# A change to a kernel

A Trainium2 kernel in raw Bass. Each change is traced through the code before it is run; then its result is given, and at the end why.

## The inputs

From the reference program:

~~~python
kernel_name = 'mk_conv_seq_d2_conv_nhwc512_r4_3c9ce2'
~~~

The reference program's inputs, by name, type and shape:

~~~text
x: float32 [4, 32, 32, 128]
L0_conv_attn_mask: float32 [16, 64, 64]
L0_conv_norm1_g: float32 [128]
L0_conv_norm1_b: float32 [128]
L0_conv_qkv_w: float32 [384, 128]
L0_conv_qkv_b: float32 [384]
L0_conv_proj_w: float32 [128, 128]
L0_conv_proj_b: float32 [128]
L0_conv_norm2_g: float32 [128]
L0_conv_norm2_b: float32 [128]
L0_conv_fc1_w: float32 [1024, 128]
L0_conv_fc1_b: float32 [1024]
L0_conv_fc2_w: float32 [128, 512]
L0_conv_fc2_b: float32 [128]
L1_conv_Wq: float32 [128, 16]
L1_conv_bq: float32 [16]
L1_conv_Wk: float32 [128, 16]
L1_conv_bk: float32 [16]
L1_conv_Wv: float32 [128, 128]
L1_conv_bv: float32 [128]
L1_conv_gamma: float32 [1]
~~~

## The kernel

This version passes the check below. Parts that the changes do not touch are left out, as marked.

~~~python
from contextlib import ExitStack
import concourse.bass as bass
import numpy as np
from concourse import mybir
F32 = mybir.dt.float32
F16 = mybir.dt.float16
BF16 = mybir.dt.bfloat16
ALU = mybir.AluOpType
ACT = mybir.ActivationFunctionType
AX = mybir.AxisListType
B, H, W, DIM = 4, 32, 32, 128
WIN, SHIFT = 8, 4
HEADS, HD = 16, 8
NWIN = (H // WIN) * (W // WIN)
WTOK = WIN * WIN
PAIRS = NWIN * B // 2
TOK = B * H * W
CHUNK = 512
CHUNKS = TOK // CHUNK
TPC = CHUNK // 128
HIDDEN = 4 * DIM
HBLK = HIDDEN // 128
CQK = DIM // 8
NB = H * W
BT = NB // 128
# ... lines 26 to 31 stand in the diff
def at(start, size):
    return bass.ds(start, size)
def build(nc, t):
    ctx = ExitStack()
    with ctx:
        def sb(name, shape, dt=F32):
            return ctx.enter_context(nc.sbuf_tensor(name, shape, dt))
        def sem(name):
            return ctx.enter_context(nc.semaphore(name))
        qkv_w = sb("qkv_w", [128, 3 * DIM])
        qkv_b = sb("qkv_b", [33, 3 * DIM])
        g1b1 = sb("g1b1", [128, 4])
        w_scaled = sb("w_scaled", [128, 2 * HIDDEN])
        qkv_w16 = sb("qkv_w16", [128, 2, 3 * DIM], F16)
        qkv_b16 = sb("qkv_b16", [33, 3 * DIM], F16)
        sel33 = sb("sel33", [33, 128], F16)
        rope = sb("rope", [128, 2, 2, HD])
        ident = sb("ident", [128, 128])
        ident16 = sb("ident16", [128, 128], F16)
        identb = sb("identb", [128, 128], BF16)
        proj_w = sb("proj_w", [64, 2, DIM])
        proj_b = sb("proj_b", [128, DIM])
        fc1_w = sb("fc1_w", [128, 2 * HIDDEN])
        fc1_w16 = sb("fc1_w16", [128, 2, 2 * HIDDEN], F16)
        fc1_b = sb("fc1_b", [128, 2 * HBLK])
        fc1_bias = sb("fc1_bias", [128, 2 * HBLK])
        fc2_w = sb("fc2_w", [128, HBLK, DIM])
        fc2_ws = sb("fc2_ws", [128, HBLK, DIM])
        cols = sb("cols", [128, 4])
        fg_w = sb("fg_w", [128, 2, 64])
        fg_b = sb("fg_b", [64, 4])
        wv = sb("wv", [128, DIM])
        ln_const = sb("ln_const", [128, 3, TPC])
        ones = sb("ones", [128, 128])
# ... lines 66 to 69 left out
        x_all = sb("x_all", [128, PAIRS, DIM])
        a_all = sb("a_all", [128, PAIRS, 2, HP, HD])
        until_mlp = ExitStack()
        xn_all = until_mlp.enter_context(nc.sbuf_tensor("xn_all", [128, PAIRS, 2, 128], F16))
        v_hi = until_mlp.enter_context(nc.sbuf_tensor("v_hi", [128, 2, HP, 2, 2, HD + 1], F16))
        v_lo = until_mlp.enter_context(nc.sbuf_tensor("v_lo", [128, 2, HP, 2, 2, HD + 1], F16))
        ps = ctx.enter_context(nc.psum_tensor("ps", [128, 8, 512], F32))
        loaded = sem("loaded")
        x_loaded = [sem(f"x_loaded{c}") for c in range(CHUNKS)]
# ... lines 79 to 114 left out
        def wait(eng, s, value):
            if not isinstance(value, int) or value > 0:
                eng.wait_ge(s, value)
        N_LOADS = 20
        with ExitStack() as st:
            def tmp(name, shape, dt=F32):
                return st.enter_context(nc.sbuf_tensor(name, shape, dt))
# ... lines 122 to 131 left out
            with nc.Block() as block:
                @block.sync
                def _(sp):
                    for c in range(CHUNKS):
                        sp.dma_start(x_all[:, TPC * c:TPC * c + TPC, :],
                                     t["x"][:, TPC * c:TPC * c + TPC, :]).then_inc(x_loaded[c], 16)
                        if c == 0:
                            for dst, name in ((qkv_w, "qkv_w"), (qkv_b, "qkv_b"), (g1b1, "g1b1"), (ident16, "ident16"),
                                              (ident, "ident"), (sel33, "sel33")):
                                sp.dma_start(dst[:], t[name]).then_inc(loaded, 16)
                    for dst, name in ((rope, "rope"), (mask_f, "mask"), (identb, "identb"), (proj_w, "proj_w"),
# ... lines 143 to 145 left out
                        sp.dma_start(dst[:], t[name]).then_inc(loaded, 16)
                @block.vector
                def _(dve):
# ... lines 149 to 157 left out
                    def ready(c):
                        dve.wait_ge(ln_turned, c + 1)
                        dve.tensor_copy(xn_all[:, TPC * c:TPC * c + TPC].rearrange("p t s q -> p (t s q)"),
                                        ps[:, c % 2, :].bitcast(F16)).then_inc(ln_ready, 1)
# ... lines 162 to 181 left out
                    dve.tensor_copy(qkv_w16[:, 0, :], w_scaled[:, 0:3 * DIM]).then_inc(prep_dve, 1)
# ... lines 183 to 205 left out
                    dve.tensor_tensor(fc1_bias[:], ps[:, 3, 0:2 * HBLK], fc1_b[:], ALU.add).then_inc(prep_dve, 1)
# ... lines 207 to 209 left out
                    dve.tensor_scalar(fc2_ws[:], fc2_w[:], 1.0 / WSCALE, None, ALU.mult).then_inc(prep_dve, 1)
# ... lines 211 to 213 left out
                    dve.tensor_tensor(mrest[:], m, mask16[:, 0], ALU.subtract).then_inc(prep_dve, 1)
# ... lines 215 to 217 left out
                    dve.tensor_tensor(mask16[:, 2], mrest[:], mask16[:, 1], ALU.subtract).then_inc(prep_dve, 1)
# ... lines 219 to 252 left out
                def _(act):
                    for c in range(CHUNKS):
# ... lines 255 to 258 left out
                        act.activation(xh[:, c % 2, :], xn[:, c % 2, :], ACT.Copy).then_inc(ln_hi, 1)
# ... lines 260 to 277 left out
        with ExitStack() as st:
            def tmp(name, shape, dt=F32):
                return st.enter_context(nc.sbuf_tensor(name, shape, dt))
# ... lines 281 to 288 left out
            mx = tmp("mx", [128, 2, HEADS])
# ... lines 290 to 302 left out
            def steps(eng, body):
                for n in range(FIRST, LOOP_FROM):
                    body(n, n // 2, n % 2)
                with eng.Fori(LOOP_FROM // 2, LOOP_TO // 2) as it:
                    for u in range(2):
                        body(it * 2 + u, it, u)
                for n in range(LOOP_TO, LAST + 1):
                    body(n, n // 2, n % 2)
            def valid(n, lag):
                return not isinstance(n, int) or 0 <= n - lag < PAIRS
            def turned_keys(copy, u, groups):
                for j in groups:
                    rows = slice(ROWS * j, ROWS * j + ROWS)
                    last = copy(k_t[rows, u, j], t1_ps[rows, 1])
                return last
            with nc.Block() as block:
                @block.tensor
                def _(pe):
                    pe.wait_ge(ln_ready, CHUNKS)
# ... lines 322 to 324 left out
                    def project(out, i, cols):
# ... lines 326 to 328 left out
                        return pe.matmul(out, sel33[:], qkv_b16[:, cols], start=False, stop=True,
                                         skip_group_check=True)
# ... lines 331 to 347 left out
                    def body(n, it, u, parts):
# ... lines 349 to 395 left out
                def _(dve):
# ... lines 397 to 401 left out
                    def body(n, it, u):
# ... lines 403 to 411 left out
                        if valid(n, 0):
# ... lines 413 to 418 left out
                            dve.tensor_scalar(hi, mx[:, u, :], -1.0 / MSCALE, None, ALU.mult).then_inc(mhi_done, 1)
                            dve.wait_ge(mhi_done, n + 1)
                            dve.scalar_tensor_tensor(out=lo, in0=mx[:, u, :], scalar=-1.0 / MSCALE, in1=hi,
                                                     op0=ALU.mult, op1=ALU.subtract).then_inc(mlo_done, 1)
                        if valid(n, 2):
                            dve.wait_ge(vhi_done, n - 1)
                            for e in range(2):
                                rows = slice(64 * e, 64 * e + 64)
# ... lines 427 to 434 left out
                        if valid(n, 3):
                            i = n - 3
                            dve.wait_ge(pv_done, n - 2)
                            for r in range(2):
                                rows = slice(64 * r, 64 * r + 64)
# ... lines 440 to 442 left out
                            for r in range(2):
                                rows = slice(64 * r, 64 * r + 64)
# ... lines 445 to 451 left out
                def _(act):
# ... lines 453 to 456 left out
                    def body(n, it, u):
                        v = 1 - u
                        if valid(n, 1):
                            act.wait_ge(st_done, n)
                            wait(act, plo_done, n - 2)
                            act.activation(e_buf[:, v], ps[:, ST_BANK:ST_BANK + 2, :].rearrange("p b (h q) -> p (b h) q", h=8),
                                           ACT.Exp).then_inc(exp_done, 1)
                        if valid(n, -1):
                            act.wait_ge(qt_ready, n + 2)
                            turned_keys(copy, v, (2, 3)).then_inc(ka_ready, 1)
                        if valid(n, 0):
                            act.wait_ge(t2_done, n + 1)
                            copy(q_t2[:, u], t2_ps).then_inc(q2_ready, 1)
                        if valid(n, 1):
                            act.wait_ge(v_done, n)
                            wait(act, pv_done, n - 2)
                            for e in range(2):
                                rows = slice(64 * e, 64 * e + 64)
                                last = copy(v_hi[rows, v, :, e, :, 0:HD],
                                            v_ps[rows, :].rearrange("p (h r d) -> p h r d", r=2, d=HD))
                            last.then_inc(vhi_done, 1)
                        if valid(n, -2):
                            act.wait_ge(r_done, n + 3)
                            copy(q_rows[:, u, :, 0:16].rearrange("p h (r d) -> p h r d", r=2),
                                 rot[:, u, 0].unsqueeze(2).broadcast_to([128, HEADS, 2, HD]))
                            copy(k_rows[:, u].rearrange("p h (r d) -> p h r d", d=HD)[:, :, 0:3:2, :],
                                 rot[:, u, 1].unsqueeze(2).broadcast_to([128, HEADS, 2, HD])).then_inc(hi_done, 1)
                        if valid(n, 1):
                            act.wait_ge(exp_done, n)
                            wait(act, pv_done, n - 2)
                            copy(p_hi[:, v], e_buf[:, v]).then_inc(phi_done, 1)
                    steps(act, body)
                @block.gpsimd
                def _(pool):
                    pool.wait_ge(rows_set, 4)
                    def body(n, it, u):
                        v = 1 - u
                        if valid(n, -1):
                            pool.wait_ge(hi_done, n + 2)
                            pool.tensor_tensor(q_rows[:, v, :, 16:24], rot[:, v, 0], q_rows[:, v, :, 0:8], ALU.subtract)
                            pool.memset(q_rows[:, v, :, MAXROW:MAXROW + 2], 0.0)
                            pool.tensor_tensor(k_rows[:, v, :, 8:16], rot[:, v, 1], k_rows[:, v, :, 0:8], ALU.subtract)\
                                .then_inc(lo_done, 1)
                        if valid(n, -2):
                            pool.wait_ge(rope_done, n + 3)
                            wait(pool, hi_done, n + 1)
                            pool.tensor_tensor(
                                rot[:, u].rearrange("p a h (s d) -> p (a h) s d", s=2),
                                ta[:, u].rearrange("p a h (s d) -> p (a h) s d", s=2),
                                tb[:, u].rearrange("p a h (s d) -> p (a h) s d", s=2)[:, :, ::-1, :], ALU.add)\
                                .then_inc(r_done, 1)
                        if valid(n, 2):
                            pool.wait_ge(phi_done, n - 1)
                            pool.tensor_tensor(p_lo[:, u], e_buf[:, u], p_hi[:, u], ALU.subtract).then_inc(plo_done, 1)
                    steps(pool, body)
        until_mlp.close()
        x2_all = sb("x2_all", [128, B, NWIN, WTOK])
# ... lines 514 to 534 left out
        x2_done = sem("x2_done")
        with ExitStack() as st:
            def tmp(name, shape, dt=F32):
                return st.enter_context(nc.sbuf_tensor(name, shape, dt))
# ... lines 539 to 555 left out
            def steps(eng, body):
                body(0, 0, True, False)
                body(1, 1, True, True)
                with eng.Fori(1, CHUNKS // 2) as it:
                    for u in range(2):
                        body(it * 2 + u, u, True, True)
                body(CHUNKS, 0, False, True)
            with nc.Block() as block:
                @block.gpsimd
                def _(pool):
                    pool.wait_ge(norm_done, PAIRS)
                    def body(c, u, front, back):
                        if not front:
                            return
                        wait(pool, a_turned, c - 1)
                        pool.tensor_copy(a_s[:, u].rearrange("p t e d -> p (t e d)"),
                                         a_all[:, at(c * TPC, TPC)].rearrange("p t e h d -> p (t e h d)"))\
                            .then_inc(a_ready, 1)
                        wait(pool, x1_ready, c - 1)
                        pool.tensor_tensor(xb[:, u], x_all[:, at(c * TPC, TPC)],
                                           proj_b[:].unsqueeze(1).broadcast_to([128, TPC, DIM]), ALU.add).then_inc(xb_ready, 1)
                        pool.wait_ge(l2_stats, c * 2 + 2)
                        wait(pool, l2_norm, c - 1)
                        pool.tensor_tensor(veps[:, u, :], mv[:, u, :, 1], ln_const[:, 1, :], ALU.add).then_inc(l2_pool, 1)
                        pool.tensor_tensor(nmean[:, u, :], mv[:, u, :, 0], ln_const[:, 2, :], ALU.mult).then_inc(l2_pool, 1)
                        pool.wait_ge(l2_pool, c * 3 + 2)
                        pool.tensor_tensor(rstd[:, u, :], veps[:, u, :], ln_const[:, 0, :], ALU.pow).then_inc(l2_pool, 1)
                        pool.wait_ge(l2_pool, c * 3 + 3)
                        pool.tensor_tensor(nmr[:, u, :], nmean[:, u, :], rstd[:, u, :], ALU.mult).then_inc(l2_rstd, 1)
                        pool.wait_ge(l2_hi, c + 1)
                        wait(pool, l2_turned, c - 1)
                        pool.tensor_tensor(yl[:, u, :], yn[:, u, :], yh[:, u, :], ALU.subtract).then_inc(l2_lo, 1)
                    steps(pool, body)
                @block.tensor
                def _(pe):
                    pe.wait_ge(norm_done, PAIRS)
                    def fc1(c, u, k, bank, done):
# ... lines 593 to 595 left out
                        last.then_inc(done, 1)
                    def fc2(c, k):
                        pe.wait_ge(h_done, c * HBLK + k + 1)
                        pe.matmul(ps[:, 7, :], fc2_ws[:, k, :], hid[:, k % 2, :], start=(k == 0), stop=False,
                                  skip_group_check=True).then_inc(h_used, 1)
                    def body(c, u, front, back):
                        if front:
                            pe.wait_ge(a_ready, c + 1)
                            wait(pe, at_act, c)
                            wait(pe, at_dve, c)
                            for k in range(2 * TPC):
                                last = pe.matmul(ps[0:64, k // 4, 128 * (k % 4):128 * (k % 4) + 128],
                                                 a_s[:, u, k // 2, k % 2, :], ident[:], start=(k % 4 == 0), stop=True,
                                                 skip_group_check=True)
                            last.then_inc(a_turned, 1)
                        if back:
                            b = c - 1
                            v = 1 - u
                            for k in range(HBLK):
                                if k == 0:
                                    pe.wait_ge(l2_ready, b + 1)
                                wait(pe, silu_done, b * HBLK + (k - 1) if not isinstance(b, int) or b * HBLK + k > 1 else 0)
                                fc1(b, v, HBLK + k, 3 + 2 * (k % 2), gate_done)
                                wait(pe, h_done, b * HBLK + (k - 1) if not isinstance(b, int) or b * HBLK + k > 1 else 0)
                                fc1(b, v, k, 4 + 2 * (k % 2), up_done)
                                if k == 1:
                                    wait(pe, x2_done, b)
                                if k >= 1:
                                    fc2(b, k - 1)
                        if front:
                            pe.wait_ge(at_act, c + 1)
                            pe.wait_ge(at_dve, c + 1)
                            wait(pe, l2_ready, c)
                            for k in range(TPC):
                                for r in range(2):
                                    last = pe.matmul(ps[:, 2, 128 * k:128 * k + 128],
                                                     a_t[:, u, r, 2 * k:2 * k + 2, :],
                                                     proj_w[:, r, :], start=(k == 0 and r == 0), stop=(r == 1),
                                                     skip_group_check=True)
# ... lines 635 to 652 left out
                def _(dve):
                    def body(c, u, front, back):
                        if front:
                            dve.wait_ge(a_turned, c + 1)
                            wait(dve, prj_done, c - 1)
                            dve.tensor_copy(a_t[:, u, :, 0:TPC, :], ps[0:64, 0, :].rearrange("p (k r q) -> p r k q", r=2, q=64))\
                                .then_inc(at_dve, 1)
                        if back:
                            b = c - 1
                            for k in range(HBLK):
                                dve.wait_ge(up_done, b * HBLK + k + 1)
                                dve.wait_ge(silu_done, b * HBLK + k + 1)
                                if k >= 2 or not isinstance(b, int) or b > 0:
                                    dve.wait_ge(h_used, b * HBLK + k - 1)
                                dve.scalar_tensor_tensor(out=hid[:, k % 2, :], in0=ps[:, 4 + 2 * (k % 2), :],
                                                         scalar=fc1_bias[:, k:k + 1], in1=sg[:, k % 2, :], op0=ALU.add,
                                                         op1=ALU.mult).then_inc(h_done, 1)
                        if front:
                            dve.wait_ge(prj_done, c + 1)
                            dve.wait_ge(xb_ready, c + 1)
                            wait(dve, mlp_done, c - 1)
                            dve.tensor_tensor(x1[:, u].rearrange("p t q -> p (t q)"), ps[:, 2, :],
                                              xb[:, u].rearrange("p t q -> p (t q)"), ALU.add).then_inc(x1_ready, 1)
                            dve.wait_ge(x1_ready, c + 1)
                            wait(dve, l2_rstd, c - 1)
# ... lines 678 to 686 left out
                            wait(dve, l2_lo, c - 1)
                            for k in range(TPC):
                                last = dve.tensor_scalar(yn[:, u, 128 * k:128 * k + 128], x1[:, u, k, :],
                                                         rstd[:, u, k:k + 1], nmr[:, u, k:k + 1], ALU.mult, ALU.add)
                            last.then_inc(l2_norm, 1)
                            dve.wait_ge(l2_turned, c + 1)
                            dve.tensor_copy(y_t[:, u].rearrange("p s q -> p (s q)"), ps[:, 2, :].bitcast(F16))\
                                .then_inc(l2_ready, 1)
                    steps(dve, body)
                @block.scalar
                def _(act):
                    def body(c, u, front, back):
                        if front:
                            act.wait_ge(a_turned, c + 1)
                            wait(act, prj_done, c - 1)
                            act.activation(a_t[:, u, :, TPC:2 * TPC, :],
                                           ps[0:64, 1, :].rearrange("p (k r q) -> p r k q", r=2, q=64), ACT.Copy).then_inc(at_act, 1)
                        if back:
                            b = c - 1
                            for k in range(HBLK):
                                act.wait_ge(gate_done, b * HBLK + k + 1)
                                if k >= 2 or not isinstance(b, int) or b > 0:
                                    act.wait_ge(h_done, b * HBLK + k - 1)
                                act.activation(sg[:, k % 2, :], ps[:, 3 + 2 * (k % 2), :], ACT.Silu,
                                               bias=fc1_bias[:, HBLK + k:HBLK + k + 1], scale=1.0 / WSCALE)\
                                    .then_inc(silu_done, 1)
                        if front:
                            act.wait_ge(l2_norm, c + 1)
                            wait(act, l2_turned, c - 1)
                            act.activation(yh[:, u, :], yn[:, u, :], ACT.Copy).then_inc(l2_hi, 1)
                        if back:
                            b = c - 1
                            act.wait_ge(mlp_done, b + 1)
                            act.activation(x2_all[:, :, at(b * 2, 2), :],
                                           ps[:, 7, :].rearrange("p (w b q) -> p b w q", w=2, b=B),
# ... lines 722 to 909 stand in the diff
    pos = np.arange(WIN, dtype=np.float32)
    ang = pos[:, None] * inv
    rows = np.broadcast_to(ang[:, None, :], (WIN, WIN, d1)).reshape(WTOK, d1)
    cols = np.broadcast_to(ang[None, :, :], (WIN, WIN, d1)).reshape(WTOK, d1)
    a = np.concatenate([rows, cols], 1).astype(np.float32)
    cos, sin = np.cos(a), np.sin(a)
    c = np.concatenate([cos, cos], 1)
    s = np.concatenate([sin, -sin], 1)
    table = np.stack([c, s]) / WSCALE
    both = np.stack([table * HD ** -0.5, table], 2)
    both = np.concatenate([both, both], 1)
    return np.ascontiguousarray(both.transpose(1, 0, 2, 3)).astype(np.float32)
def kernel(**inputs):
    import concourse.bacc as bacc
    from concourse.bass_utils import run_bass_kernel_spmd
    def a(name):
        return np.asarray(inputs[name])
    def L0(name):
        return a("L0_conv_" + name)
    def L1(name):
        return a("L1_conv_" + name)
    x = np.roll(a("x"), (-SHIFT, -SHIFT), (1, 2))
    nh, nw = H // WIN, W // WIN
    x = x.reshape(B, nh, WIN, nw, WIN, DIM).transpose(1, 3, 0, 2, 4, 5).reshape(PAIRS, 2 * WTOK, DIM)
    ch = np.arange(DIM).reshape(HP, 2, HD).transpose(1, 0, 2).reshape(DIM)
    qkv_w, qkv_b = L0("qkv_w"), L0("qkv_b")
    proj = L0("proj_w")[:, ch].T.reshape(2, 64, DIM).transpose(1, 0, 2)
    mask = L0("attn_mask")
    both = np.stack([mask.transpose(1, 0, 2), mask.transpose(2, 0, 1)], 1)
    fc1_b = L0("fc1_b").reshape(2 * HBLK, 128).T
    zero = np.zeros(DIM, np.float32)
# ... lines 941 to 944 left out
    data = {
        "x": x.transpose(1, 0, 2),
        "qkv_w": qkv_w.T,
        "qkv_b": np.broadcast_to(qkv_b, (33, 3 * DIM)),
        "g1b1": np.stack([L0("norm1_g"), L0("norm1_b"), L0("norm2_g"), L0("norm2_b")], 1),
        "ident16": np.eye(128, dtype=np.float16),
        "ident": np.eye(128, dtype=np.float32),
# ... lines 952 to 956 left out
        "proj_b": np.broadcast_to(L0("proj_b"), (128, DIM)),
        "fc1_w": L0("fc1_w").T,
        "fc1_b": fc1_b,
        "fc2_w": L0("fc2_w").T.reshape(HBLK, 128, DIM).transpose(1, 0, 2),
        "cols": np.stack([L0("fc2_b"), np.broadcast_to(L1("gamma"), (DIM,)), L1("bv"), zero], 1),
        "fg_w": np.stack([np.tile(L1("Wq"), (1, 4)), np.tile(L1("Wk"), (1, 4))], 1),
        "fg_b": np.stack([np.tile(L1("bq"), 4), np.tile(L1("bk"), 4), lo_f, lo_g], 1),
        "wv": L1("Wv"),
        "ln_const": np.broadcast_to(np.array([-0.5, EPS, -1], np.float32)[:, None], (128, 3, TPC)),
# ... lines 966 to 978 left out
~~~

## The check

Each version is built for the chip and then run in the instruction-level simulator with its race detector on. The run must end, and the outputs must be finite and agree with the reference within bounds. A version can fail by a data race, a semaphore race, a deadlock, NaN or inf, wrong values, a read of memory that it has not written, or a refusal by the build. The simulator fills memory that was never written with NaN and refuses most reads of bytes that still belong to an earlier tile.

## Change 1, to the kernel above

~~~diff
--- before.py
+++ after.py
@@ -26,6 +26,7 @@
 EPS = 1e-5
 WSCALE = 64.0
 MSCALE = 256.0
+RSCALE = 1024.0
 ROWS = 32
 HP = HEADS // 2
 MAXROW = 3 * HD
@@ -722,188 +723,251 @@
                                            ACT.Identity, bias=cols[:, 0:1], scale=1.0).then_inc(x2_done, 1)
                     steps(act, body)
         xs_ready = sem("xs_ready")
+        xg_done = sem("xg_done")
         fg_done = sem("fg_done")
-        fg_f32 = sem("fg_f32")
         fg_hi = sem("fg_hi")
         fg_ready = sem("fg_ready")
         v4_done = sem("v4_done")
-        v_ready = sem("v_ready")
+        v4_ready = sem("v4_ready")
         s4_done = sem("s4_done")
         max4_done = sem("max4_done")
+        mh_tmp = sem("mh_tmp")
+        mh_ready = sem("mh_ready")
         mt_done = sem("mt_done")
-        mrow_tmp = sem("mrow_tmp")
         mrow_ready = sem("mrow_ready")
         st4_done = sem("st4_done")
         exp4_done = sem("exp4_done")
         sum_done = sem("sum_done")
         pv4_done = sem("pv4_done")
         den_done = sem("den_done")
-        rden_done = sem("rden_done")
-        scaled_done = sem("scaled_done")
+        o_raw_ready = sem("o_raw_ready")
+        rec4_done = sem("rec4_done")
+        r_turned = sem("r_turned")
+        div_done = sem("div_done")
         o_ready = sem("o_ready")
         stored = [sem(f"stored{u}") for u in range(2)]
         pads_set = sem("pads_set")
-        KR = 97
+        SUMS = BT - 1
+        E_BUFS = 4
         with ExitStack() as st:
             def tmp(name, shape, dt=F32):
                 return st.enter_context(nc.sbuf_tensor(name, shape, dt))
-            xs = tmp("xs", [128, NB])
+            xs = tmp("xs", [128, 2, NB])
+            xg = tmp("xg", [128, 2, NB])
+            gbv = tmp("gbv", [128, 1])
             fg = tmp("fg", [64, 2, NB])
             fgh = tmp("fgh", [64, 2, NB], F16)
-            f_rows = tmp("f_rows", [128, NB], F16)
-            g_rows = tmp("g_rows", [128, NB], F16)
-            val = tmp("val", [128, BT, DIM])
+            f_rows = tmp("f_rows", [128, 2, NB], F16)
+            g_rows = tmp("g_rows", [128, 2, NB], F16)
+            val = tmp("val", [128, 2, BT, DIM])
             mx = tmp("mx4", [128, BT])
-            mtmp = tmp("mtmp", [128, NB], F16)
-            e4 = tmp("e4", [128, 3, NB])
+            mh = tmp("mh", [128, BT, 64], F16)
+            e4 = tmp("e4", [128, E_BUFS, NB])
             acc = tmp("acc", [128, 2, NB])
-            rden = tmp("rden", [128, NB])
-            o4 = tmp("o4", [128, NB])
+            o_raw = tmp("o_raw", [128, NB])
+            gamma_s = tmp("gamma_s", [128, 1])
+            rec4 = tmp("rec4", [128, BT])
+            rh = tmp("rh", [128, 2, BT], F16)
+            o4 = tmp("o4", [128, 2, 512])
             ob = tmp("ob", [128, 2, NB])
-            def batches(eng, body):
-                with eng.Fori(0, B // 2) as it:
+            S4, ST4, PV4, AUX = 0, 2, 4, 6
+            def two(bank, rows=slice(0, 128)):
+                return ps[rows, bank:bank + 2, :].rearrange("p a b -> p (a b)")
+            def steps(eng, body):
+                body(-1, -1, 1, False, True)
+                with eng.Fori(0, (B - 2) // 2) as it:
                     for u in range(2):
-                        body(it * 2 + u, it, u)
+                        body(it * 2 + u, it, u, True, True)
+                body(B - 2, B // 2 - 1, 0, True, True)
+                body(B - 1, B // 2 - 1, 1, True, False)
             with nc.Block() as block:
                 @block.gpsimd
                 def _(pool):
-                    pool.memset(f_rows[64:128, :], 0.0).then_inc(pads_set, 1)
-                    pool.memset(g_rows[64:128, :], 0.0).then_inc(pads_set, 1)
-                    pool.wait_ge(pads_set, 2)
-                    for r in (64, 96):
-                        pool.memset(g_rows[r:r + 1, :], MSCALE).then_inc(pads_set, 1)
-                    pool.wait_ge(pads_set, 4)
-                    pool.wait_ge(x2_done, CHUNKS)
-                    pool.sem_inc(o_ready, 1)
-                    def body(b, it, u):
-                        pool.wait_ge(o_ready, b + 1)
-                        pool.tensor_copy(xs[:], x2_all[:, at(b, 1)].rearrange("p a w q -> p (a w q)")).then_inc(xs_ready, 1)
+                    for k, (rows, value) in enumerate(((f_rows[64:128], 0.0), (g_rows[64:128], 0.0), (mh[:], 0.0),
+                                                       (g_rows[64:65], MSCALE), (g_rows[96:97], MSCALE))):
+                        wait(pool, pads_set, k)
+                        pool.memset(rows, value).then_inc(pads_set, 1)
+                    def fixed_place(b, u):
+                        pool.tensor_copy(xs[:, u], x2_all[:, at(b, 1)].rearrange("p a w q -> p (a w q)")).then_inc(xs_ready, 1)
+                    def body(b, half, u, cur, nxt):
+                        if not cur:
+                            pool.wait_ge(pads_set, 5)
+                            pool.wait_ge(x2_done, CHUNKS)
+                            for k in range(2):
+                                fixed_place(k, k)
+                            return
                         for k in range(1, BT):
                             pool.wait_ge(exp4_done, b * BT + k + 1)
-                            a = e4[:, 0, :] if False else None
-                            pool.wait_ge(sum_done, b * BT + k)
-                            pool.tensor_tensor(acc[:, k % 2, :], acc[:, (k + 1) % 2, :], e4[:, k % 3, :], ALU.add)\
-                                .then_inc(sum_done, 1)
-                    batches(pool, body)
+                            if k == 1:
+                                wait(pool, den_done, b)
+                                pool.tensor_tensor(acc[:, 1, :], e4[:, 0, :], e4[:, 1, :], ALU.add).then_inc(sum_done, 1)
+                            else:
+                                pool.wait_ge(sum_done, b * SUMS + k - 1)
+                                pool.tensor_tensor(acc[:, k % 2, :], acc[:, (k + 1) % 2, :], e4[:, k % E_BUFS, :], ALU.add)\
+                                    .then_inc(sum_done, 1)
+                            if k == 4 and (not isinstance(b, int) or b + 2 < B):
+                                pool.wait_ge(xg_done, b + 1)
+                                fixed_place(b + 2, u)
+                    steps(pool, body)
                 @block.tensor
                 def _(pe):
-                    pe.wait_ge(pads_set, 4)
-                    def body(b, it, u):
-                        pe.wait_ge(xs_ready, b + 1)
+                    pe.wait_ge(pads_set, 5)
+                    def out4(b, u, m):
+                        pe.wait_ge(exp4_done, b * BT + m + 1)
+                        if m == 0:
+                            wait(pe, o_raw_ready, b)
                         for k in range(2):
-                            for n in range(2):
-                                last = pe.matmul(ps[0:64, 2 * k + n, :], fg_w[:, k, :], xs[:, 512 * n:512 * n + 512],
-                                                 start=True, stop=True)
-                            last.then_inc(fg_done, 1)
+                            last = pe.matmul(ps[:, PV4 + k, :], val[:, u, m, :], e4[:, m % E_BUFS, 512 * k:512 * k + 512],
+                                             start=(m == 0), stop=(m == BT - 1))
+                        last.then_inc(pv4_done, 1)
+                    def body(b, half, u, cur, nxt):
+                        v = 1 - u
+                        if nxt:
+                            pe.wait_ge(xs_ready, b + 2)
+                            for k, bank in enumerate((S4, ST4)):
+                                for n in range(2):
+                                    last = pe.matmul(ps[0:64, bank + n, :], fg_w[:, k, :],
+                                                     xs[:, v, 512 * n:512 * n + 512], start=True, stop=True)
+                                last.then_inc(fg_done, 1)
+                            wait(pe, div_done, b * 2)
+                            wait(pe, v4_ready, b + 1)
+                            for n in range(BT):
+                                last = pe.matmul(ps[:, AUX + n // 4, 128 * (n % 4):128 * (n % 4) + 128],
+                                                 xs[:, v, 128 * n:128 * n + 128], wv[:], start=(n % 4 == 0), stop=True,
+                                                 skip_group_check=True)
+                            last.then_inc(v4_done, 1)
+                            pe.wait_ge(fg_hi, b * 2 + 4)
                         for n in range(BT):
-                            last = pe.matmul(ps[:, 4 + n // 4, 128 * (n % 4):128 * (n % 4) + 128],
-                                             xs[:, 128 * n:128 * n + 128], wv[:], start=(n % 4 == 0), stop=True,
-                                             skip_group_check=True)
-                        last.then_inc(v4_done, 1)
-                        pe.wait_ge(v_ready, b + 1)
-                        pe.wait_ge(fg_ready, b * 2 + 2)
-                        for n in range(BT):
-                            if n >= 2:
-                                pe.wait_ge(max4_done, b * BT + n - 1)
-                            for m in range(2):
-                                last = pe.matmul(ps[:, 4 + 2 * (n % 2) + m, :], f_rows[0:64, 128 * n:128 * n + 128],
-                                                 g_rows[0:64, 512 * m:512 * m + 512], start=True, stop=True)
-                            last.then_inc(s4_done, 1)
-                        pe.wait_ge(max4_done, b * BT + BT)
-                        for n in range(BT):
-                            last = pe.matmul(ps[64:128, n // 4, 128 * (n % 4):128 * (n % 4) + 128],
-                                             mx[:, n:n + 1].broadcast_to([128, 64]), ident[:], start=(n % 4 == 0),
-                                             stop=True, skip_group_check=True)
-                        last.then_inc(mt_done, 1)
-                        pe.wait_ge(mrow_ready, b * 2 + 2)
-                        def pv(m):
-                            pe.wait_ge(exp4_done, b * BT + m + 1)
-                            for k in range(2):
-                                last = pe.matmul(ps[:, 2 + k, :], val[:, m, :], e4[:, m % 3, 512 * k:512 * k + 512],
-                                                 start=(m == 0), stop=(m == BT - 1))
-                            last.then_inc(pv4_done, 1)
-                        for m in range(BT):
-                            if m >= 2:
-                                pe.wait_ge(exp4_done, b * BT + m - 1)
-                            for k in range(2):
-                                last = pe.matmul(ps[:, 4 + 2 * (m % 2) + k, :], g_rows[0:KR, 128 * m:128 * m + 128],
-                                                 f_rows[0:KR, 512 * k:512 * k + 512], start=True, stop=True)
-                            last.then_inc(st4_done, 1)
-                            if m >= 1:
-                                pv(m - 1)
-                        pv(BT - 1)
-                        pe.wait_ge(sum_done, b * BT + BT)
-                        for k in range(2):
-                            last = pe.matmul(ps[:, k, :], ones[:], acc[:, (BT - 1) % 2, 512 * k:512 * k + 512],
-                                             start=True, stop=True)
-                        last.then_inc(den_done, 1)
-                    batches(pe, body)
+                            if cur:
+                                if n == 0:
+                                    pe.wait_ge(mrow_ready, b + 1)
+                                wait(pe, exp4_done, b * BT + n)
+                                for k in range(2):
+                                    last = pe.matmul(ps[:, ST4 + k, :], g_rows[:, u, 128 * n:128 * n + 128],
+                                                     f_rows[:, u, 512 * k:512 * k + 512], start=True, stop=True)
+                                last.then_inc(st4_done, 1)
+                                if n >= 1:
+                                    out4(b, u, n - 1)
+                            if nxt:
+                                if n == 0:
+                                    pe.wait_ge(fg_ready, b * 2 + 4)
+                                wait(pe, max4_done, b * BT + BT + n)
+                                for m in range(2):
+                                    last = pe.matmul(ps[:, S4 + m, :], f_rows[0:64, v, 128 * n:128 * n + 128],
+                                                     g_rows[0:64, v, 512 * m:512 * m + 512], start=True, stop=True)
+                                last.then_inc(s4_done, 1)
+                        if cur:
+                            out4(b, u, BT - 1)
+                            pe.wait_ge(sum_done, b * SUMS + SUMS)
+                            if nxt:
+                                pe.wait_ge(v4_ready, b + 2)
+                            for n in range(BT):
+                                last = pe.matmul(ps[:, AUX, n:n + 1], acc[:, (BT - 1) % 2, 128 * n:128 * n + 128],
+                                                 ones[:, 0:1], start=(n == 0), stop=True, skip_group_check=True)
+                            last.then_inc(den_done, 1)
+                        if nxt:
+                            pe.wait_ge(mh_ready, b + 2)
+                            for n in range(BT):
+                                last = pe.matmul(ps[64:128, S4 + n // 4, 128 * (n % 4):128 * (n % 4) + 128], mh[:, n, :],
+                                                 ident16[:], start=(n % 4 == 0), stop=True, skip_group_check=True)
+                            last.then_inc(mt_done, 1)
+                        if cur:
+                            pe.wait_ge(rec4_done, b * 3 + 3)
+                            for n in range(BT):
+                                for k in range(2):
+                                    last = pe.matmul(ps[:, AUX + n // 4, 128 * (n % 4):128 * (n % 4) + 128],
+                                                     rh[:, k, n:n + 1].broadcast_to([128, 128]), ident16[:],
+                                                     start=(n % 4 == 0 and k == 0), stop=(k == 1), skip_group_check=True)
+                            last.then_inc(r_turned, 1)
+                    steps(pe, body)
                 @block.vector
                 def _(dve):
-                    def body(b, it, u):
-                        for k, rows in ((0, f_rows), (1, g_rows)):
-                            dve.wait_ge(fg_f32, b * 2 + k + 1)
-                            dve.tensor_copy(fgh[:, k, :], fg[:, k, :]).then_inc(fg_hi, 1)
-                            dve.wait_ge(fg_hi, b * 2 + k + 1)
-                            dve.scalar_tensor_tensor(out=rows[0:64, :], in0=fgh[:, k, :], scalar=fg_b[:, 2 + k:3 + k],
-                                                     in1=fg[:, k, :], op0=ALU.mult, op1=ALU.add).then_inc(fg_ready, 1)
-                        for n in range(BT):
-                            dve.wait_ge(s4_done, b * BT + n + 1)
-                            dve.tensor_reduce(mx[:, n:n + 1],
-                                              ps[:, 4 + 2 * (n % 2):6 + 2 * (n % 2), :].rearrange("p a b -> p (a b)"),
-                                              AX.X, ALU.max).then_inc(max4_done, 1)
-                        dve.wait_ge(mt_done, b + 1)
-                        m64 = ps[64:65, 0:2, :].rearrange("p a b -> p (a b)")
-                        m96 = ps[96:97, 0:2, :].rearrange("p a b -> p (a b)")
-                        dve.tensor_scalar(mtmp[96:97, :], m96, -1.0 / MSCALE, None, ALU.mult).then_inc(mrow_tmp, 1)
-                        dve.tensor_scalar(f_rows[64:65, :], m64, -1.0 / MSCALE, None, ALU.mult).then_inc(mrow_ready, 1)
-                        dve.wait_ge(mrow_tmp, b + 1)
-                        dve.scalar_tensor_tensor(out=f_rows[96:97, :], in0=m96, scalar=-1.0 / MSCALE,
-                                                 in1=mtmp[96:97, :], op0=ALU.mult, op1=ALU.subtract)\
-                            .then_inc(mrow_ready, 1)
-                        dve.wait_ge(exp4_done, b * BT + 1)
-                        dve.tensor_copy(acc[:, 0, :], e4[:, 0, :]).then_inc(sum_done, 1)
-                        dve.wait_ge(den_done, b + 1)
-                        dve.reciprocal(rden[:], ps[:, 0:2, :].rearrange("p a b -> p (a b)")).then_inc(rden_done, 1)
-                        dve.wait_ge(rden_done, b + 1)
-                        dve.wait_ge(pv4_done, b * BT + BT)
-                        dve.tensor_tensor(o4[:], ps[:, 2:4, :].rearrange("p a b -> p (a b)"), rden[:], ALU.mult)\
-                            .then_inc(scaled_done, 1)
-                        dve.wait_ge(scaled_done, b * 2 + 1)
-                        dve.tensor_scalar(rden[:], o4[:], cols[:, 2:3], cols[:, 1:2], ALU.add, ALU.mult)\
-                            .then_inc(scaled_done, 1)
-                        dve.wait_ge(scaled_done, b * 2 + 2)
-                        dve.wait_ge(stored[u], it * 16 + 16)
-                        dve.tensor_tensor(ob[:, u, :], rden[:], xs[:], ALU.add).then_inc(o_ready, 1)
-                    batches(dve, body)
+                    dve.wait_ge(pads_set, 5)
+                    dve.tensor_tensor(gbv[:], cols[:, 1:2], cols[:, 2:3], ALU.mult).then_inc(pads_set, 1)
+                    dve.tensor_scalar(gamma_s[:], cols[:, 1:2], 1.0 / RSCALE, None, ALU.mult).then_inc(pads_set, 1)
+                    dve.wait_ge(pads_set, 7)
+                    def body(b, half, u, cur, nxt):
+                        v = 1 - u
+                        if nxt:
+                            for k, rows in ((0, f_rows), (1, g_rows)):
+                                dve.wait_ge(fg_hi, b * 2 + k + 3)
+                                dve.scalar_tensor_tensor(out=rows[0:64, v, :], in0=fgh[:, k, :],
+                                                         scalar=fg_b[:, 2 + k:3 + k], in1=fg[:, k, :], op0=ALU.mult,
+                                                         op1=ALU.add).then_inc(fg_ready, 1)
+                            for n in range(BT):
+                                dve.wait_ge(s4_done, b * BT + BT + n + 1)
+                                dve.tensor_reduce(mx[:, n:n + 1], two(S4), AX.X, ALU.max).then_inc(max4_done, 1)
+                            dve.wait_ge(max4_done, b * BT + 2 * BT)
+                            dve.tensor_scalar(mh[:, :, 0], mx[:], -1.0 / MSCALE, None, ALU.mult).then_inc(mh_tmp, 1)
+                            dve.wait_ge(mh_tmp, b + 2)
+                            dve.scalar_tensor_tensor(out=mh[:, :, 32], in0=mx[:], scalar=-1.0 / MSCALE, in1=mh[:, :, 0],
+                                                     op0=ALU.mult, op1=ALU.subtract).then_inc(mh_ready, 1)
+                        if cur:
+                            dve.wait_ge(den_done, b + 1)
+                            dve.reciprocal(rec4[:], ps[:, AUX, 0:BT]).then_inc(rec4_done, 1)
+                            dve.wait_ge(rec4_done, b * 3 + 1)
+                            dve.tensor_scalar(rh[:, 0, :], rec4[:], RSCALE, None, ALU.mult).then_inc(rec4_done, 1)
+                            dve.wait_ge(rec4_done, b * 3 + 2)
+                            dve.scalar_tensor_tensor(out=rh[:, 1, :], in0=rec4[:], scalar=RSCALE, in1=rh[:, 0, :],
+                                                     op0=ALU.mult, op1=ALU.subtract).then_inc(rec4_done, 1)
+                        if nxt:
+                            dve.wait_ge(mt_done, b + 2)
+                            dve.tensor_copy(f_rows[64:128, v, :], two(S4, slice(64, 128))).then_inc(mrow_ready, 1)
+                        if cur:
+                            dve.wait_ge(r_turned, b + 1)
+                            dve.wait_ge(o_raw_ready, b + 1)
+                            for k in range(2):
+                                dve.tensor_tensor(o4[:, k, :], o_raw[:, 512 * k:512 * k + 512], ps[:, AUX + k, :], ALU.mult)\
+                                    .then_inc(div_done, 1)
+                            dve.wait_ge(stored[u], half * 32 + 32)
+                            for k in range(2):
+                                dve.wait_ge(div_done, b * 2 + k + 1)
+                                dve.scalar_tensor_tensor(out=ob[:, u, 512 * k:512 * k + 512], in0=o4[:, k, :],
+                                                         scalar=gamma_s[:], in1=xg[:, u, 512 * k:512 * k + 512],
+                                                         op0=ALU.mult, op1=ALU.add).then_inc(o_ready, 1)
+                    steps(dve, body)
                 @block.scalar
                 def _(act):
-                    def body(b, it, u):
-                        for k in range(2):
-                            act.wait_ge(fg_done, b * 2 + k + 1)
-                            act.activation(fg[:, k, :], ps[0:64, 2 * k:2 * k + 2, :].rearrange("p a b -> p (a b)"),
-                                           ACT.Identity, bias=fg_b[:, k:k + 1], scale=1.0).then_inc(fg_f32, 1)
-                        act.wait_ge(v4_done, b + 1)
-                        act.activation(val[:].rearrange("p n d -> p (n d)"), ps[:, 4:6, :].rearrange("p a b -> p (a b)"),
-                                       ACT.Copy).then_inc(v_ready, 1)
-                        for m in range(BT):
-                            act.wait_ge(st4_done, b * BT + m + 1)
-                            if m >= 3:
-                                act.wait_ge(pv4_done, b * BT + m - 2)
-                                act.wait_ge(sum_done, b * BT + m - 2)
-                            act.activation(e4[:, m % 3, :], ps[:, 4 + 2 * (m % 2):6 + 2 * (m % 2), :]
-                                           .rearrange("p a b -> p (a b)"), ACT.Exp).then_inc(exp4_done, 1)
-                    batches(act, body)
+                    act.wait_ge(pads_set, 7)
+                    def body(b, half, u, cur, nxt):
+                        v = 1 - u
+                        if nxt:
+                            for k, bank in enumerate((S4, ST4)):
+                                act.wait_ge(fg_done, b * 2 + k + 3)
+                                wait(act, fg_ready, b * 2 + 2)
+                                for dst, done in ((fg, None), (fgh, fg_hi)):
+                                    last = act.activation(dst[:, k, :], two(bank, slice(0, 64)), ACT.Identity,
+                                                          bias=fg_b[:, k:k + 1], scale=1.0)
+                                last.then_inc(fg_hi, 1)
+                            act.wait_ge(v4_done, b + 2)
+                            act.activation(val[:, v].rearrange("p n d -> p (n d)"), two(AUX), ACT.Copy).then_inc(v4_ready, 1)
+                        if cur:
+                            for m in range(BT):
+                                act.wait_ge(st4_done, b * BT + m + 1)
+                                if m >= E_BUFS:
+                                    act.wait_ge(pv4_done, b * BT + m - E_BUFS + 1)
+                                    act.wait_ge(sum_done, b * SUMS + max(m - E_BUFS, 1))
+                                act.activation(e4[:, m % E_BUFS, :], two(ST4), ACT.Exp).then_inc(exp4_done, 1)
+                                if m == 0:
+                                    act.activation(xg[:, u, :], xs[:, u, :], ACT.Identity, bias=gbv[:], scale=1.0)\
+                                        .then_inc(xg_done, 1)
+                            act.wait_ge(pv4_done, b * BT + BT)
+                            wait(act, div_done, b * 2)
+                            act.activation(o_raw[:], two(PV4), ACT.Copy).then_inc(o_raw_ready, 1)
+                    steps(act, body)
                 @block.sync
                 def _(sp):
                     for u in range(2):
-                        sp.sem_inc(stored[u], 16)
-                    def body(b, it, u):
-                        sp.wait_ge(o_ready, b + 2)
-                        sp.dma_start(t["out"][at(b, 1)].rearrange("a p n -> (a p) n"), ob[:, u, :]).then_inc(stored[u], 16)
-                    batches(sp, body)
+                        sp.sem_inc(stored[u], 32)
+                    def body(b, half, u, cur, nxt):
+                        if cur:
+                            for k in range(2):
+                                sp.wait_ge(o_ready, b * 2 + k + 1)
+                                sp.dma_start(t["out"][at(b, 1), :, 512 * k:512 * k + 512].rearrange("a p n -> (a p) n"),
+                                             ob[:, u, 512 * k:512 * k + 512]).then_inc(stored[u], 16)
+                    steps(sp, body)
                     for u in range(2):
-                        sp.wait_ge(stored[u], 16 * (B // 2 + 1))
+                        sp.wait_ge(stored[u], 32 * (B // 2 + 1))
 def _rope_tables():
     d1 = HD // 4
     inv = (10000.0 ** (-(np.arange(d1, dtype=np.float32) / d1))).astype(np.float32)
~~~

### Trace

1. The diff, hunk by hunk.
 - The constant `RSCALE = 1024.0` is added.
 - Semaphores: `fg_f32`, `v_ready`, `mrow_tmp`, `rden_done` and `scaled_done` go. `xg_done`, `v4_ready`, `mh_tmp`, `mh_ready`, `o_raw_ready`, `rec4_done`, `r_turned` and `div_done` come. `SUMS = 7`, `E_BUFS = 4`.
 - Buffers: `xs`, `f_rows`, `g_rows` and `val` are doubled. `xg`, `gbv`, `mh`, `o_raw`, `gamma_s`, `rec4` and `rh` are new. `e4` gets four slots.
 - Banks: S4 = 0-1, ST4 = 2-3, PV4 = 4-5, AUX = 6-7.
 - `steps` runs b = -1 (nxt only), 0 and 1 in the Fori, 2 (both), 3 (cur only).
 - Pool: pads, `xs` placement two batches ahead, sums.
 - PE: f/g and values of b+1, interleaved ST4 and S4, denominators, `mt` turn, reciprocal turn.
 - DVE: rows, maxima, reciprocal split, division, output. ACT: `fg`, `fgh`, `val`, exp, `xg`, `o_raw`. SP: two half stores per batch.

2. Space. The new temporaries come to about 87 KiB against about 62 KiB, beside `x_all`, `a_all` and `x2_all` at 16 KiB each and the weights. The growth is moderate and the full total has left-out parts, so no sum is formed.

3. Pads. Pool increments `pads_set` five times, each behind `wait(pool, pads_set, k)`. DVE waits 5, adds two, and ACT waits 7. The DVE increments cannot meet a pool wait early. `mh` is zeroed whole before DVE writes columns 0 and 32. `gbv` and `gamma_s` are written before ACT and DVE use them.

4. f/g path. At b = -1, `fg_done` reaches 1 and 2, and ACT waits b*2+k+3 = 1 and 2. ACT writes `fg`, then `fgh` with the increment; its queue is strict FIFO. At b = 0, `wait(act, fg_ready, 2)` protects `fg` and `fgh`. PE waits `fg_hi` b*2+4 before ST matmuls overwrite ST4. The earlier exp reads of ST4 were covered by `out4(b-1, .., 7)`, which waits `exp4_done` at 8b. This closes.

5. Maxima. `wait(pe, max4_done, b*BT + BT + n)` at b = -1 gives n, so the single S4 pair is safe. `mt` writes rows 64:128 of banks 0-1 after `mh_ready`, which follows all eight reductions. Could the next body's fg matmuls collide with DVE's copy of those rows? They write rows 0:64, which are other quadrants, and the Trainium skill's page "PSUM — Partial Sum Buffer" says different quadrants of one bank may be accessed together. The full-height S4 write at n = 0 follows `pe.wait_ge(mrow_ready, b + 1)`. This closes.

6. Values of the maximum. Row 64 gets hi and row 96 gets lo, each times 256 from `g_rows`; the other pad rows are zero on both sides. The full 128-row contraction therefore adds only -max.

7. Exp and sums. At m = 4, ACT reuses slot 0 after `pv4_done` 8b+1 and `sum_done` 7b+1. At m = 5, slot 1 was read by the same first sum, which `max(1,1)` covers. At m = 6 the wait is 7b+2. Across batches, PE waited `sum_done` 7b+7 before the next `st4_done`. `acc` slot 1 waits `den_done` b. This closes.

8. `xs` and `xg`. Body -1 places batches 0 and 1; at k = 4, b = 0 and 1 place 2 and 3 after `xg_done` b+1. f/g and value matmuls of batch b ran in body b-1. `xg[:, u]` at b = 2 is overwritten after `st4_done` 17, which follows `mrow_ready` 3. DVE produces that in body 1, after body 0's outputs. This closes.

9. AUX. PE's writes to it and DVE's division reads of it are in turn:
 - values of b+1, after `wait(pe, div_done, b * 2)`
 - denominators in bank 6, columns 0:8, after `if nxt: pe.wait_ge(v4_ready, b + 2)`
 - turned reciprocals, after `rec4_done` 3b+3
 - DVE's division reads of `ps[:, AUX + k, :]`, which increment `div_done`.

 At b = 0, 1 and 2 the nxt branch waits `div_done` 0, 2 and 4, so divisions of batch b-1 are finished. At b = 3, `nxt` is False: both the `div_done` wait and the `v4_ready` wait are skipped. Does anything else order PE's denominator write for batch 3 after DVE's division reads for batch 2, which give `div_done` 5 and 6?

10. Every PE wait in body 3 before that write is followed back.
 - `mrow_ready` 4 comes from DVE's body 2, but from `tensor_copy(f_rows[64:128...])`, which stands before the batch 2 division.
 - `exp4_done` up to 32: ACT's exps wait `st4_done`, `pv4_done` and `sum_done` only. ACT's last division wait before them is `wait(act, div_done, b * 2)` at b = 2, value 4. Its wait for 6 stands after all exps of batch 3.
 - `o_raw_ready` 3 at m = 0 shows that ACT copied batch 2. DVE's division waits for that same event; it does not precede it.
 - `sum_done` 28: pool waits `exp4_done`, `den_done` 3 and its own sums, nothing from DVE's division. The `xg_done` branch is off at b = 3.

 No path exists. `ps[:, AUX, n:n + 1]` for n = 0..7, with `start=(n == 0)`, writes bank 6 on all quadrants. DVE's read at k = 0 covers columns 0:512 of the same bank. It normally ends much earlier, since eight exps stand between, but only by timing.

11. Remaining places. `rh` is rewritten after DVE itself waited `r_turned` b. `o_raw` waits `div_done` 2b. `val[:, v]` follows `pv4_done` 8b. `stored[u]` starts at 32, DVE waits 32 and 64, and the end waits 96, each the full sum of what was issued. The cycle check: PE's value work needs `div_done` 2b, DVE needs `o_raw_ready` and `r_turned` of the older batch, both issued before, so no deadlock appears. 1024/den with den at least about 1 fits fp16, and hi plus lo keeps precision; gamma/1024 undoes the scale.

12. Weighing. Counts, liveness and arithmetic hold. One fault stands: in the last body, PE's denominator matmuls into bank 6 are unordered against DVE's division read of batch 2 in bank 6. The missing edge exists on every schedule, though actual overlap is improbable. A detector working from order should report it. The forecast is a data race in PSUM.

Verdict before the run: it fails with a data race (chance of passing: 14 in 100).

### Result

The version failed with a data race.

~~~text
PsumBankConflict: PSUM bank conflict (core 0): PE WRITE(ps) and the earlier DVE READ(ps) both use PSUM bank 6, partitions 0-31, and nothing orders them: the earlier instruction is DVE instruction #805 and engine PE is only synchronized with DVE instructions through #804.
Prior Instruction I-4906 : DVE TensorTensor wait:S[o_raw_ready]>=3 out=[dt.float32@o4_set:[[1024, 128], [1, 512]]] in=[dt.float32@o_raw_set:[[1024, 128], [1, 512]], dt.float32@ps_set+3072:[[4096, 128], [1, 512]]] op=AluOpType.mult  update:S[div_done]++1
Current Instruction I-4726 :  PE Matmult wait:S[sum_done]>=28 out=[dt.float32@ps_set+3072:[[4096, 128], [1, 1]]] in=[dt.float32@ones_set:[[128, 128], [1, 1]], dt.float32@acc_set+1024:[[2048, 128], [1, 128]]] start_tensor_calc=True stop_tensor_calc=True tile_size=(128, 128) tile_position=(0, 0) 
~~~

## Trying a fix

Steps 9 and 10 found this: DVE #805 is batch 2's first division, reading AUX bank 6; PE's write behind `sum_done` 28 is batch 3's first denominator. With `nxt` False, a repair can supply the skipped wait, `div_done` at `b * 2`, before that matmul.

~~~diff
--- before.py
+++ after.py
@@ -862,4 +862,6 @@
                             if nxt:
                                 pe.wait_ge(v4_ready, b + 2)
+                            else:
+                                pe.wait_ge(div_done, b * 2)
                             for n in range(BT):
                                 last = pe.matmul(ps[:, AUX, n:n + 1], acc[:, (BT - 1) % 2, 128 * n:128 * n + 128],
~~~

At b = 3 the new wait asks for `div_done` 6, so both divisions of batch 2 precede the AUX writes. They need only `r_turned` 3 and `o_raw_ready` 3, which come without batch 3's denominators, so no cycle arises. Increments 7 and 8 follow `r_turned` 4, after the wait. The remaining risk is a fault in the last output or store that the stop hid; the printed counts there agree, so a pass is likely. Chance of passing: 90 in 100.

The patched version passed the check.

The run confirms the patch in the simulator; the patched version was not run on a chip. It cures the fault: the wait runs at b = 3 alone and orders both divisions before the denominators. Bank 6 needs `div_done` 5; waiting for 6 gives up the possible overlap of the bank 7 division with those matmuls. Bank 7 is protected anyway, since `rec4_done` 12 follows that division in DVE's queue. Nothing of the change is undone.

## Why change 1 failed

In the earlier bodies the `if nxt` branch protected these lines: `wait(pe, div_done, b * 2)` stands ahead of the value matmuls, and PE's queue carries that order on to the denominators.

The deciding rule is in the Trainium skill's page "PSUM — Partial Sum Buffer": the chip does not arbitrate accesses by two engines to one bank and quadrant. An overlap raises an error and can spoil the read.

On a chip. The hazard is therefore real, though eight exps of batch 3 stand between, so an actual overlap is unlikely (not run).

The trace in hindsight. The forecast was right, and for the reported cause. Steps 9 and 10 decided it, and they hold.

Step 2 is false in "about 87 KiB": the new temporaries add up to about 85 KiB; the old figure of 62 KiB stands. The step formed no full total, because parts are left out; the patched version, with the same buffers, settles that space suffices. The passing result also settles, in the simulator, the deadlock and precision points of step 11.

To carry over. When a software-pipelined loop gets a last body without its prefetch half, list the waits that stood only in that half and check which accesses of the remaining half relied on them for a shared buffer or PSUM bank.
